# A change to a kernel

A Trainium2 kernel in raw Bass. Each change is traced through the code before it is run; then its result is given, and at the end why.

## The inputs

From the reference program:

~~~python
kernel_name = 'mk_adaln_ffn_d1_seqx_r2_4e7306'
~~~

The reference program's inputs, by name, type and shape:

~~~text
x: float32 [16, 512, 1024]
cond_1024: float32 [16, 512]
L0_cond_W3: float32 [512, 1024]
L0_cond_b3: float32 [1024]
L0_cond_W2: float32 [1024, 1024]
L0_cond_b2: float32 [1024]
L0_ffn_W_base: float32 [1024, 1024]
L0_ffn_b_base: float32 [1024]
L0_ffn_A_s: float32 [1024, 16]
L0_ffn_B_s: float32 [16, 1024]
L0_ffn_A_r: float32 [6, 1024, 16]
L0_ffn_B_r: float32 [6, 16, 1024]
L0_ffn_W_router: float32 [1024, 6]
L0_ffn_b_router: float32 [6]
~~~

## The kernel

This version passes the check below. Parts that the changes do not touch are left out, as marked.

~~~python
from contextlib import ExitStack
import concourse.bass as bass
from concourse import mybir
F32 = mybir.dt.float32
F32R = mybir.dt.float32r
ALU = mybir.AluOpType
ACT = mybir.ActivationFunctionType
AX = mybir.AxisListType
P = 128
NPROD = 7
H = 4
G11, G22, G12, G21 = range(4)
ONTO = (2, 3, 4, 6)
BATCH_OF = {G11: 0, G21: 0, G12: 1, G22: 1}
HALF_OF = {G11: 0, G21: 1, G12: 0, G22: 1}
C11, C12, C22, C21 = range(4)
GB, GA = range(2)
Q11, Q12, Q21, Q22 = range(4)
def adaln_ffn(nc, xT, condT, w3, w2, b2, wbase, bbase, acat, bcat, brouter, outT, E, R):
    NB, K, _, T = xT.shape
    NP = NB // 2
    D = K * P
    QK = w3.shape[1]
    AC = P
    assert E + (E + 1) * R <= AC
    TT = T // P
    HALF = K // 2
    OPS = NPROD * H
    LAST = NP - 1
    ALL = 2 * NP
    y_dram = nc.dram_tensor("y_scratch", (NB, K, P, T), F32, kind="Internal").ap()
    hw_dram = nc.dram_tensor("hw_scratch", (NB, AC, T), F32, kind="Internal").ap()
    logits_dram = nc.dram_tensor("logits_scratch", (NB, E, T), F32, kind="Internal").ap()
    gates_dram = nc.dram_tensor("gates_scratch", (NB, E, T), F32, kind="Internal").ap()
    with ExitStack() as ctx:
        def sb(name, shape, dt=F32, stack=ctx):
            return stack.enter_context(nc.sbuf_tensor(name, shape, dt))
        def sem(name):
            return ctx.enter_context(nc.semaphore(name))
        act_hi = sb("act_hi", [P, 2 * H, T], F32R)
        act_lo = sb("act_lo", [P, 2 * H, T], F32R)
        src = sb("src", [P, 4 * H, T])
# ... lines 43 to 50 left out
        early = ExitStack()
        sb("early_pad0", [P, 3 * H, T], F32, early)
        w3_raw = sb("w3_raw", [P, 2, QK, D // 2], F32, early)
        r11 = sb("r11", [P, H, T], F32, early)
        r12 = sb("r12", [P, H, T], F32, early)
        sb("early_pad1", [P, 3 * H, T], F32, early)
        qrow = sb("qrow", [NB, D], F32, early)
        zeros = sb("zeros", [P, T], mybir.dt.bfloat16, early)
        cond_b3 = sb("cond_b3", [P, QK * NB + K], F32, early)
        cond_sb = cond_b3[:, 0:QK * NB].rearrange("p (k b) -> p k b", b=NB)
        b3_sb = cond_b3[:, QK * NB:QK * NB + K]
        early.close()
        early = ExitStack()
# ... lines 64 to 71 left out
        early = ExitStack()
# ... lines 73 to 77 left out
        stage1 = ExitStack()
# ... lines 79 to 83 left out
        ties = sb("ties", [P, TT, E, E], F32, stage1)
        sb("pad7", [P, T - 2 * TT * E * E], F32, stage1)
        b2_sb = sb("b2_sb", [P, K], F32, stage1)
        q1 = sb("q1", [P, K, NB], F32, stage1)
        qn = sb("qn", [P, K, NB], F32, stage1)
        vsum = sb("vsum", [P, 4 * H], F32, stage1)
        shift = sb("shift", [P, 4 * H], F32, stage1)
        shift2 = sb("shift2", [P, H], F32, stage1)
        ident = sb("ident", [P, P], F32, stage1)
        sb("pad8", [P, T - K - 2 * K * NB - 9 * H - P], F32, stage1)
        h_sb.append(sb("h_a", [AC, T], F32, stage1))
        grow = sb("grow", [AC, T], F32, stage1)
        br_sb = sb("br_sb", [P, E], F32, stage1)
# ... lines 97 to 105 left out
        stage1 = ExitStack()
# ... lines 107 to 122 left out
        ps = ctx.enter_context(nc.psum_tensor("ps", [P, 8, T], F32))
        Z_BANK = 4
        H_BANK = {GA: 6, GB: 7}
        Q_BANK, QT_BANK, WARM_BANK = 4, 6, 0
        q_tok = [ps[:, QT_BANK + h, 0:HALF * NB].rearrange("p (m b) -> p m b", b=NB) for h in range(2)]
        warm_set = sem("warm_set")
        cond_loaded = sem("cond_loaded")
        bias_loaded = sem("bias_loaded")
        w3_loaded = [sem(f"w3_loaded{n}") for n in range(2 * QK)]
        w2_loaded = [sem(f"w2_loaded{n}") for n in range(3 * H)]
        q_sum = sem("q_sum")
        q_copied = sem("q_copied")
        q_turned = sem("q_turned")
        q_biased = sem("q_biased")
        q_ready = sem("q_ready")
        first_hi_done = sem("first_hi_done")
# ... lines 139 to 149 left out
        const_step = sem("const_step")
        grow_set = sem("grow_set")
        x_loaded = [sem(f"x_loaded{t}") for t in range(4 * H)]
        first_sum = sem("first_sum")
        first_mean = sem("first_mean")
        first_x1 = sem("first_x1")
        x_scaled = {q: sem(f"x_scaled{q}") for q in (G11, G22, G21)}
        shift_made = [sem(f"shift_made{q}") for q in ("a1", "b2", "t1", "a2")]
        shift2_made = sem("shift2_made")
# ... lines 159 to 217 left out
        last_half_stored = sem("last_half_stored")
        def slot(g, n, k):
            return H * ((g + n) % 2) + k
        def op_no(g, n, k):
            return OPS * g + H * n + k + 1
        def used_no(g, n, k):
            return (H - 1) * (NPROD * g + n) + k + 1
        def group_no(g, n, j):
            return OPS * g + H * n + j + 1
        def four(g, j):
            return H * g + j + 1
        def scaled_no(i, q, k):
            return H * (i - (q == G11)) + k + 1
        def y_no(i, c, j):
            return 4 * H * i + H * c + j + 1
        def gate_no(i, w):
            return 2 * i + w + 1
        def loads(g, q, n=0):
            if g < NP:
                return 16 * (g + 1)
            return 16 * (NP + {G11: 1, G21: 1, G12: 3, G22: 2}[q] * (g - NP) + n + 1)
        tile = lambda q, k: H * q + k
        STEPS = 10
        WB_ORDER = (0, 1, 3, 2, 4, 5, 6)
# ... lines 242 to 244 left out
        def _(sp):
            def load_x(i, q, k):
                sp.dma_start(src[:, tile(q, k), :], xT[2 * i + BATCH_OF[q], H * HALF_OF[q] + k]
                             ).then_inc(x_loaded[tile(q, k)], 16)
            def load_y(p, q, k):
                if q == G11:
# ... lines 251 to 257 left out
                sp.dma_start(src[:, tile(q, k), :], y_dram[2 * p + BATCH_OF[q], H * HALF_OF[q] + k]
                             ).then_inc(x_loaded[tile(q, k)], 16)
            def load_next(i, q, k):
                if i < LAST:
                    load_x(i + 1, q, k)
                else:
                    load_y(0, q, k)
            def load_w3(h, k):
                sp.dma_start(w3_raw[:, h, k], w3[h, k]).then_inc(w3_loaded[h * QK + k], 16)
            def load_w2(q, raw, k):
                sp.dma_start(raw[:, k, :], w2[q // 2, H * (q % 2) + k]).then_inc(w2_loaded[H * min(q, Q21) + k], 16)
            def load_quadrant(out, q, done):
                first = K * (q // 2) + H * (q % 2)
                sp.dma_start(out, wbase[first:first + H].rearrange("k p w -> p k w")).then_inc(done, 16)
            def store_logits(i, w):
                sp.wait_ge(h_copied, gate_no(i, w))
                sp.dma_start(logits_dram[2 * i + (w == GB)], h_sb[w][0:E, :]).then_inc(logits_stored, 16)
            def load_logits(i, w):
                n = gate_no(i, w)
                sp.wait_ge(logits_stored, 16 * n)
                if n > 1:
                    sp.wait_ge(exp_done, n - 1)
                sp.dma_start(logits[:], logits_dram[2 * i + (w == GB)].rearrange("e (p t) -> p e t", t=TT)
                             ).then_inc(logits_loaded, 16)
            def store_gates(i, w):
                sp.wait_ge(gates_ready, gate_no(i, w))
                sp.dma_start(gates_dram[2 * i + (w == GB)].rearrange("e (p t) -> p e t", t=TT), wtok[:]
                             ).then_inc(gates_stored, 16)
# ... lines 286 to 295 left out
            def store_hw(i, w):
                sp.wait_ge(hw_ready, gate_no(i, w))
                sp.dma_start(hw_dram[2 * i + (w == GB)], h_sb[w][:]).then_inc(hw_stored[w], 16)
            load_w3(0, 0)
            load_w3(0, 2)
            load_w3(1, 0)
            load_x(0, G11, 0)
            load_w3(1, 2)
            for k in range(1, H):
                load_x(0, G11, k)
                load_w2(Q11, r11, k)
            for k in range(H):
                load_x(0, G21, k)
                load_w2(Q12, r12, k)
            for k in range(H):
# ... lines 311 to 320 left out
            def store_c11(i, j):
                sp.wait_ge(relu_done, four(i, j))
                sp.dma_start(y_dram[2 * i, j], buf1[:, j, :]).then_inc(buf1_stored[j], 16)
# ... lines 324 to 397 left out
            def load_ha(p):
                if p == 0:
                    sp.wait_ge(y_used, y_no(LAST, C21, H - 1))
                else:
                    sp.wait_ge(bank_done, group_no(NP + p - 1, 6, H - 1))
                sp.wait_ge(hw_stored[GA], 16 * (p + 1))
                sp.dma_start(ha_raw[:], hw_dram[2 * p]).then_inc(ha_loaded, 16)
            def load_hb(p):
                if p > 0:
                    sp.wait_ge(bank_done, group_no(NP + p - 1, 5, H - 1))
                    sp.wait_ge(hw_stored[GB], 16 * (p + 1))
                else:
                    sp.wait_ge(hw_stored[GB], 16 * NP)
                sp.dma_start(hb_raw[:], hw_dram[2 * p + 1]).then_inc(hb_loaded, 16)
            def load_hd(p):
                if p > 0:
                    sp.wait_ge(lr_lo_done, 3 * p)
                else:
                    sp.wait_ge(c21_done, four(LAST, H - 1))
                sp.dma_start(hd[:], hw_dram[2 * p]).then_inc(hd_loaded, 16)
# ... lines 418 to 490 left out
                sp.wait_ge(buf3_stored[j], 16 * ALL)
        @block.gpsimd
        def _(pool):
            nc.gpsimd.memset(ident[:], 0.0).then_inc(const_step, 1)
            nc.gpsimd.memset(earlier[:], 0.0).then_inc(const_step, 1)
            nc.gpsimd.memset(grow[:], 1.0).then_inc(grow_set, 1)
            pool.wait_ge(grow_set, 1)
            nc.gpsimd.memset(grow[0:E, :], 0.0).then_inc(grow_set, 1)
            pool.wait_ge(const_step, 2)
            nc.gpsimd.affine_select(out=ident[:], in_=ident[:], compare_op=ALU.not_equal, fill=1.0, base=0,
                                    pattern=[[-1, P]], channel_multiplier=1).then_inc(const_step, 1)
            for e in range(1, E):
                nc.gpsimd.memset(earlier[:, e, 0:e], 1.0).then_inc(const_step, 1)
            def shift_of(i, q, ks=range(H)):
                for k in ks:
                    if q == G12:
                        pool.wait_ge(t1_made, four(i, k))
                    else:
                        pool.wait_ge(x_scaled[q], scaled_no(i, q, k))
                at = slice(H * q + ks[0], H * q + ks[0] + len(ks))
                nc.gpsimd.tensor_scalar(shift[:, at], vsum[:, at], 1.0 / T, None,
                                        ALU.mult).then_inc(shift_made[q], len(ks))
            def shift2_of(i, ks=range(H)):
                k = ks[-1]
                pool.wait_ge(shift_made[G22], four(i, k))
                pool.wait_ge(shift_made[G12], four(i, k))
                nc.gpsimd.tensor_tensor(shift2[:, ks[0]:k + 1], shift[:, H * G22 + ks[0]:H * G22 + k + 1],
                                        shift[:, H * G12 + ks[0]:H * G12 + k + 1], ALU.subtract
                                        ).then_inc(shift2_made, len(ks))
            def w2_high(n, raw, k):
                nc.gpsimd.tensor_copy(w_hi[:, n, k, :], raw[:, k, :]).then_inc(w2_hi_done, 1)
            for k in range(H):
                pool.wait_ge(w2_loaded[H * Q12 + k], 16)
                w2_high(1, r12, k)
            for k in range(H):
                shift_of(0, G21, (k,))
            for k in range(H):
                shift_of(0, G22, (k,))
            for k in range(H):
                shift_of(0, G12, (k,))
                shift2_of(0, (k,))
            for i in range(1, NP):
                shift_of(i, G22)
                shift_of(i, G11)
                shift_of(i, G12)
                shift2_of(i)
                shift_of(i, G21)
        @block.scalar
        def _(act):
            def x_scale(i, q, k):
                t = tile(q, k)
                act.wait_ge(x_loaded[t], 16 * (i + 1))
                if i == 0:
                    act.wait_ge(q_ready, 1 + HALF_OF[q])
                nc.scalar.activation(src[:, t, :], src[:, t, :], ACT.Identity,
                                     scale=qn[:, H * HALF_OF[q] + k, 2 * i + BATCH_OF[q]:2 * i + BATCH_OF[q] + 1],
                                     accum_out=vsum[:, t:t + 1]).then_inc(x_scaled[q], 1)
            def free(g, n, k):
                if k < H - 1:
                    act.wait_ge(op_used, used_no(g, n, k) - 2 * (H - 1))
                else:
                    act.wait_ge(bank_done, group_no(g, n, H - 1) - 2 * H)
            def high(g, n, k, first=False):
                func, source, shifted = ACT.Copy, src, False
                if n == 2:
                    source, t = buf3, k
                else:
                    q = {0: G11, 1: G21, 3: G12, 4: G22, 5: G11, 6: G21}[n]
                    t = tile(q, k)
                if n == 2:
                    act.wait_ge(t2_made, four(g, k))
                elif n == 5:
                    act.wait_ge(t3_made, four(g, k))
                elif n == 6:
                    act.wait_ge(t4_made, four(g, k))
                elif g < NP:
                    act.wait_ge(shift_made[q], four(g - (n == 0), k))
                    shifted = True
                elif n == 3:
                    act.wait_ge(t1_made, four(g, k))
                else:
                    act.wait_ge(x_loaded[t], loads(g, q))
                    func = ACT.Copy if n == 0 else ACT.Relu
                if not first:
                    free(g, n, k)
                if shifted:
                    nc.scalar.activation(act_hi[:, slot(g, n, k), :], source[:, t, :], ACT.Identity,
                                         bias=shift[:, t:t + 1]).then_inc(hi_done, 1)
                else:
                    nc.scalar.activation(act_hi[:, slot(g, n, k), :], source[:, t, :], func).then_inc(hi_done, 1)
# ... lines 581 to 605 left out
            def copy_u2(g, j):
                act.wait_ge(bank_done, group_no(g, 2, j))
                if g > 0:
                    act.wait_ge(buf2_stored[j], 16 * g)
                if 0 < g <= NP:
                    act.wait_ge(y_used, y_no(g - 1, C21, j))
                nc.scalar.activation(buf2[:, j, :], ps[:, j, :], ACT.Copy).then_inc(u2_copied, 1)
            def copy_u4(g, j):
                act.wait_ge(bank_done, group_no(g, 3, j))
                if g == 0:
                    nc.scalar.activation(src[:, tile(G12, j), :], ps[:, j, :], ACT.Copy).then_inc(u4_copied, 1)
                    return
                act.wait_ge(t4_made, four(g, j))
                act.wait_ge(t3_made, four(g, j))
                act.wait_ge(lo_done, op_no(g, 2, j))
                nc.scalar.activation(buf3[:, j, :], ps[:, j, :], ACT.Copy).then_inc(u4_copied, 1)
            def relu(i, j):
                act.wait_ge(c11_done, four(i, j))
                nc.scalar.activation(buf1[:, j, :], buf1[:, j, :], ACT.Relu).then_inc(relu_done, 1)
            def c12(i, j):
                act.wait_ge(bank_done, group_no(i, 4, j))
                act.wait_ge(buf1_stored[j], 16 * (2 * i + 1))
                act.wait_ge(y_used, y_no(i, C11, j))
                nc.scalar.activation(buf1[:, j, :], ps[:, j, :], ACT.Relu, bias=b2_sb[:, j:j + 1]
                                     ).then_inc(c12_done, 1)
            def copy_h(i, w):
                act.wait_ge(y_used, y_no(i, C22 if w == GB else C21, H - 1))
                if i > 0:
                    act.wait_ge(hw_stored[w], 16 * i)
                nc.scalar.activation(h_sb[w][:], ps[0:AC, H_BANK[w], :], ACT.Copy).then_inc(h_copied, 1)
            def exponent(i, w):
                act.wait_ge(shift_ready, gate_no(i, w))
                nc.scalar.activation(ex[:], logits[:], ACT.Exp).then_inc(exp_done, 1)
            def first_hi(k):
                act.wait_ge(first_x1, k + 1)
                act.wait_ge(first_mean, k + 1)
                nc.scalar.activation(act_hi[:, slot(0, 0, k), :], src[:, tile(G11, k), :], ACT.Identity,
                                     bias=shift[:, tile(G11, k):tile(G11, k) + 1]).then_inc(hi_done, 1)
            def first_w2(k):
                act.wait_ge(w2_loaded[H * Q11 + k], 16)
                nc.scalar.activation(w_hi[:, 0, k, :], r11[:, k, :], ACT.Copy).then_inc(first_hi_done, 1)
            def first_total(k):
                t = tile(G11, k)
                act.wait_ge(x_loaded[t], 16)
                nc.scalar.activation(act_lo[:, slot(0, 1, k), :], src[:, t, :], ACT.Copy,
                                     accum_out=vsum[:, t:t + 1]).then_inc(first_sum, 1)
            act.dma_start(cond_b3[:], condT).then_inc(cond_loaded, 16)
            act.dma_start(w3_raw[:, 0, 1], w3[0, 1]).then_inc(w3_loaded[1], 16)
            act.dma_start(w3_raw[:, 0, 3], w3[0, 3]).then_inc(w3_loaded[3], 16)
            act.dma_start(w3_raw[:, 1, 1], w3[1, 1]).then_inc(w3_loaded[QK + 1], 16)
            act.dma_start(r11[:, 0, :], w2[0, 0]).then_inc(w2_loaded[H * Q11], 16)
            act.dma_start(w3_raw[:, 1, 3], w3[1, 3]).then_inc(w3_loaded[QK + 3], 16)
            first_total(0)
            first_w2(0)
            first_hi(0)
            first_total(1)
            first_w2(1)
            act.wait_ge(q_sum, 2)
            nc.scalar.activation(qrow[:, D // 2:D], ps[0:NB, Q_BANK + 1, :], ACT.Copy).then_inc(q_copied, 1)
            first_total(2)
            first_hi(1)
            first_w2(2)
            first_total(3)
            first_hi(2)
            first_w2(3)
            x_scale(0, G21, 0)
            first_hi(3)
            for k in range(1, H):
                x_scale(0, G21, k)
                high(0, 1, k - 1, True)
# ... lines 676 to 680 left out
            def sum_high(n, raw, k):
                act.wait_ge(s2_made if n == 2 else s1_made, k + 1)
                nc.scalar.activation(w_hi[:, n, k, :], raw[:, k, :], ACT.Copy
                                     ).then_inc(s2_hi_done if n == 2 else s1_hi_done, 1)
# ... lines 685 to 690 left out
            act.wait_ge(a_loaded, 16)
            nc.scalar.activation(a_hi[:], a_raw[:], ACT.Copy).then_inc(a_hi_made, 1)
            act.wait_ge(bias_loaded, 16 * 3)
            def wb_high(n, k):
# ... lines 695 to 707 left out
            def s3_high(k):
                act.wait_ge(s3_made, k + 1)
                nc.scalar.activation(w_hi[:, 5, k, :], r21[:, k, :], ACT.Copy).then_inc(s3_hi_done, 1)
# ... lines 711 to 831 left out
            def lr_high_a(p):
                act.wait_ge(ha_loaded, 16 * (p + 1))
                if p > 0:
                    act.wait_ge(bank_done, group_no(NP + p - 1, 6, H - 1))
                nc.scalar.activation(ha_hi[:], ha_raw[:], ACT.Copy).then_inc(lr_hi_done, 1)
# ... lines 837 to 843 left out
            def lr_high_d(p):
                act.wait_ge(hd_made, p + 1)
                act.wait_ge(lr_done, four(p, H - 1))
                nc.scalar.activation(ha_hi[:], hd[:], ACT.Copy).then_inc(lr_hi_done, 1)
# ... lines 848 to 904 left out
        @block.vector
        def _(dve):
            def condition(h):
                part = q1[:, h * HALF:(h + 1) * HALF, :]
                scaled = qn[:, h * HALF:(h + 1) * HALF, :]
                bias = b3_sb[:, h * HALF:(h + 1) * HALF].unsqueeze(2).to_broadcast([P, HALF, NB])
                dve.wait_ge(q_turned, h + 1)
                nc.vector.tensor_tensor(part, q_tok[h], bias, ALU.add).then_inc(q_biased, 1)
                dve.wait_ge(q_biased, 2 * h + 1)
                nc.vector.tensor_scalar(scaled, part, 0.0, float(T), ALU.max, ALU.mult).then_inc(q_biased, 1)
                nc.vector.tensor_scalar(part, part, 0.0, None, ALU.max).then_inc(q_ready, 1)
            def first_w2_low(k):
                dve.wait_ge(first_hi_done, k + 1)
                nc.vector.tensor_tensor(w_lo[:, 0, k, :], r11[:, k, :], w_hi[:, 0, k, :].bitcast(F32),
                                        ALU.subtract).then_inc(w2_lo_done, 1)
            def w2_low(n, raw, ks=range(H)):
                for k in ks:
                    if n == 4:
                        dve.wait_ge(s4_hi_done, k + 1)
                    elif n == 5:
                        dve.wait_ge(s3_hi_done, k + 1)
                    elif n == 6:
                        dve.wait_ge(a22_hi_done, k + 1)
                    elif n == 1:
                        dve.wait_ge(w2_hi_done, k + 1)
                    else:
                        dve.wait_ge(s2_hi_done if n == 2 else s1_hi_done, k + 1)
                    nc.vector.tensor_tensor(w_lo[:, n, k, :], raw[:, k, :], w_hi[:, n, k, :].bitcast(F32),
                                            ALU.subtract).then_inc(w2_lo_done, 1)
            def low(g, n, k):
                s = slot(g, n, k)
                if n == 2:
                    source = buf3[:, k, :]
                else:
                    t = tile({0: G11, 1: G21, 3: G12, 4: G22, 5: G11, 6: G21}[n], k)
                    source = src[:, t, :]
                dve.wait_ge(hi_done, op_no(g, n, k))
                if g < NP and n in (0, 1, 3, 4):
                    nc.vector.scalar_tensor_tensor(act_lo[:, s, :], source, shift[:, t:t + 1],
                                                   act_hi[:, s, :].bitcast(F32), ALU.add,
                                                   ALU.subtract).then_inc(lo_done, 1)
                elif g >= NP and n in (1, 4):
                    nc.vector.scalar_tensor_tensor(act_lo[:, s, :], source, 0.0, act_hi[:, s, :].bitcast(F32),
                                                   ALU.max, ALU.subtract).then_inc(lo_done, 1)
                else:
                    nc.vector.tensor_tensor(act_lo[:, s, :], source, act_hi[:, s, :].bitcast(F32),
                                            ALU.subtract).then_inc(lo_done, 1)
            def t1(g, k):
                t, a = tile(G12, k), tile(G11, k)
                if g < NP:
                    dve.wait_ge(x_loaded[t], 16 * (g + 1))
                    if g > 0:
                        dve.wait_ge(x_scaled[G11], scaled_no(g, G11, k))
                    nc.vector.scalar_tensor_tensor(src[:, t, :], src[:, t, :], qn[:, k, 2 * g + 1:2 * g + 2],
                                                   src[:, a, :], ALU.mult, ALU.subtract,
                                                   accum_out=vsum[:, t:t + 1]).then_inc(t1_made, 1)
                else:
                    dve.wait_ge(x_loaded[t], loads(g, G12))
                    dve.wait_ge(x_loaded[a], loads(g, G11))
                    nc.vector.tensor_tensor(src[:, t, :], src[:, t, :], src[:, a, :], ALU.subtract
                                            ).then_inc(t1_made, 1)
            def t2(g, k):
# ... lines 967 to 976 left out
                else:
                    dve.wait_ge(x_loaded[tile(G22, k)], loads(g, G22))
                    nc.vector.scalar_tensor_tensor(buf3[:, k, :], src[:, tile(G22, k), :], 0.0,
                                                   src[:, tile(G12, k), :], ALU.max, ALU.subtract).then_inc(t2_made, 1)
            def t3(g, k):
                t = tile(G11, k)
# ... lines 983 to 998 left out
            def add_bank(bank, bias, buf, done):
                nc.vector.scalar_tensor_tensor(buf, ps[:, bank, :], bias, buf, ALU.add, ALU.add).then_inc(done, 1)
            def c11(g, j):
                dve.wait_ge(p0_copied, four(g, j))
                dve.wait_ge(bank_done, group_no(g, 1, j))
                bias = b2_sb if g < NP else bb_sb
                add_bank(Z_BANK + (j % 2 if g > 0 else j), bias[:, j:j + 1], buf1[:, j, :], c11_done)
# ... lines 1006 to 1015 left out
            def c21(g, j):
                dve.wait_ge(u2_copied, four(g, j))
                dve.wait_ge(bank_done, group_no(g, 6, j))
                bias = b2_sb if g < NP else bb_sb
                add_bank(j, bias[:, H + j:H + j + 1], buf2[:, j, :], c21_done)
# ... lines 1021 to 1055 left out
                def then_next(ins):
                    step[0] += 1
                    ins.then_inc(gate_step, 1)
                    dve.wait_ge(gate_step, STEPS * (n - 1) + step[0])
# ... lines 1060 to 1078 left out
            def gate_apply(i, w):
                n = gate_no(i, w)
                h = h_sb[w]
                dve.wait_ge(grow_loaded, 16 * E * n)
                nc.vector.tensor_tensor(h[:], h[:], grow[:], ALU.mult).then_inc(hw_ready, 1)
            nc.vector.memset(zeros[:], 0.0).then_inc(warm_set, 1)
            dve.wait_ge(q_sum, 1)
            nc.vector.tensor_copy(qrow[:, 0:D // 2], ps[0:NB, Q_BANK, :]).then_inc(q_copied, 1)
            dve.wait_ge(cond_loaded, 16)
            condition(0)
            def first_scale(k):
                t = tile(G11, k)
                dve.wait_ge(x_loaded[t], 16)
                dve.wait_ge(q_ready, 1)
                dve.wait_ge(first_sum, k + 1)
                nc.vector.tensor_scalar(src[:, t, :], src[:, t, :], qn[:, k, 0:1], None,
                                        ALU.mult).then_inc(first_x1, 1)
                nc.vector.tensor_tensor(shift[:, t:t + 1], vsum[:, t:t + 1], q1[:, k, 0:1],
                                        ALU.mult).then_inc(first_mean, 1)
            first_scale(0)
            first_w2_low(0)
            low(0, 0, 0)
            first_scale(1)
            for k in range(1, H):
                first_w2_low(k)
                if k < H - 1:
                    first_scale(k + 1)
                if k == 2:
                    condition(1)
                low(0, 0, k)
            for k in range(H):
                w2_low(1, r12, (k,))
                if k > 0:
                    low(0, 1, k - 1)
# ... lines 1113 to 1116 left out
            def sums(k):
                dve.wait_ge(w2_loaded[H * Q21 + k], 32)
                nc.vector.tensor_tensor(s12[:, k, :], r21[:, k, :], r22[:, k, :], ALU.add).then_inc(s1_made, 1)
                dve.wait_ge(s1_made, k + 1)
                nc.vector.tensor_tensor(s2[:, k, :], s12[:, k, :], r11[:, k, :], ALU.subtract).then_inc(s2_made, 1)
            sums(0)
            for k in range(H):
# ... lines 1124 to 1126 left out
                w2_low(2, s2, (k,))
                low(0, 2, k)
            dve.wait_ge(bias_loaded, 16 * 3)
            dve.wait_ge(const_step, 2 + E)
            def first_pair():
                for k in range(H):
                    w2_low(3, s12, (k,))
                    low(0, 3, k)
                c11(0, 0)
                c11(0, 1)
                for k in range(H):
                    dve.wait_ge(s2_made, k + 1)
                    dve.wait_ge(w2_lo_done, H + k + 1)
                    nc.vector.tensor_tensor(r12[:, k, :], r12[:, k, :], s2[:, k, :], ALU.subtract).then_inc(s4_made, 1)
                for k in range(H):
                    w2_low(4, r12, (k,))
                    low(0, 4, k)
                dve.wait_ge(a_hi_made, 1)
                nc.vector.tensor_tensor(a_lo[:], a_raw[:], a_hi[:].bitcast(F32), ALU.subtract).then_inc(a_made, 1)
                c11(0, 2)
                c11(0, 3)
                t3(0, 0)
                t3(0, 1)
                y_low(0, C11, 0)
                for k in range(H):
                    nc.vector.tensor_tensor(r21[:, k, :], r11[:, k, :], r21[:, k, :], ALU.subtract).then_inc(s3_made, 1)
                w2_low(5, r21, (0, 1))
                y_low(0, C11, 1)
                t3(0, 2)
                t3(0, 3)
                w2_low(5, r21, (2, 3))
                y_low(0, C11, 2)
                for j in range(H):
                    low(0, 5, j)
                y_low(0, C11, 3)
                for j in range(H):
                    t4(0, j)
                y_low(0, C12, 0)
                c22(0, 0)
                y_low(0, C12, 1)
                c22(0, 1)
                w2_low(6, r22)
                low(0, 6, 0)
                low(0, 6, 1)
                y_low(0, C12, 2)
                low(0, 6, 2)
                low(0, 6, 3)
                c22(0, 2)
                y_low(0, C12, 3)
                c22(0, 3)
            def wb_low(n, k):
                dve.wait_ge(wb_hi_done, wb_no(n, k))
                nc.vector.tensor_tensor(w_lo[:, n, k, :], wl_raw[:, 2 if n == 3 else n, k, :],
                                        w_hi[:, n, k, :].bitcast(F32), ALU.subtract).then_inc(wb_lo_done, 1)
            def wb_sum_1(k):
                dve.wait_ge(wl_loaded[2], 16)
                dve.wait_ge(wh_loaded[2], 16)
                nc.vector.tensor_tensor(wl_raw[:, 2, k, :], wl_raw[:, 2, k, :], wh_raw[:, 2, k, :],
                                        ALU.add).then_inc(wb_s1, 1)
            def wb_sum_2(k):
                dve.wait_ge(wb_lo_done, wb_no(3, k))
                dve.wait_ge(wh_loaded[2], 32)
                nc.vector.tensor_tensor(wl_raw[:, 2, k, :], wl_raw[:, 2, k, :], wh_raw[:, 2, k, :],
                                        ALU.subtract).then_inc(wb_s2, 1)
            def wb_sum_4(k):
                dve.wait_ge(wb_s2, k + 1)
                dve.wait_ge(wl_loaded[4], 16)
                nc.vector.tensor_tensor(wl_raw[:, 4, k, :], wl_raw[:, 4, k, :], wl_raw[:, 2, k, :],
                                        ALU.subtract).then_inc(wb_s4, 1)
            def wb_sum_3(k):
                dve.wait_ge(wl_loaded[5], 16)
                dve.wait_ge(wh_loaded[5], 16)
                nc.vector.tensor_tensor(wl_raw[:, 5, k, :], wl_raw[:, 5, k, :], wh_raw[:, 5, k, :],
                                        ALU.subtract).then_inc(wb_s3, 1)
# ... lines 1201 to 1292 left out
            def lr_low_a(p):
                dve.wait_ge(lr_hi_done, 3 * p + 1)
                nc.vector.tensor_tensor(ha_lo[:], ha_raw[:], ha_hi[:].bitcast(F32),
                                        ALU.subtract).then_inc(lr_lo_done, 1)
# ... lines 1297 to 1304 left out
            def lr_low_d(p):
                dve.wait_ge(lr_hi_done, 3 * p + 3)
                nc.vector.tensor_tensor(ha_lo[:], hd[:], ha_hi[:].bitcast(F32), ALU.subtract).then_inc(lr_lo_done, 1)
            def c11_add_low(p, j):
                dve.wait_ge(c11_done, four(NP + p, j))
                dve.wait_ge(lr_done, four(p, j))
                nc.vector.tensor_tensor(buf1[:, j, :], ps[:, Z_BANK + j % 2, :], buf1[:, j, :],
                                        ALU.add).then_inc(c11_low, 1)
            def c11_add_x(p, j):
                dve.wait_ge(c11_low, four(p, j))
                dve.wait_ge(x_loaded[tile(G12, j)], loads(NP + p, G12, 1))
                nc.vector.tensor_tensor(buf1[:, j, :], src[:, tile(G12, j), :], buf1[:, j, :],
                                        ALU.add).then_inc(c11_out, 1)
            def c12_out(p, j):
                dve.wait_ge(bank_done, group_no(NP + p, 4, j))
                dve.wait_ge(x12_loaded[j], 16 * (p + 1))
                add_bank(j, bb_sb[:, j:j + 1], buf1[:, j, :], c12_done)
            def u4_add_x(p, j):
                dve.wait_ge(u4_copied, four(NP + p, j))
                dve.wait_ge(x_loaded[tile(G12, j)], loads(NP + p, G12, 2))
                nc.vector.tensor_tensor(buf3[:, j, :], src[:, tile(G12, j), :], buf3[:, j, :],
                                        ALU.add).then_inc(x22_added, 1)
            def u2_add_x(p, j):
                dve.wait_ge(u2_copied, four(NP + p, j))
                dve.wait_ge(x_loaded[tile(G22, j)], loads(NP + p, G22, 1))
                nc.vector.tensor_tensor(buf2[:, j, :], src[:, tile(G22, j), :], buf2[:, j, :],
                                        ALU.add).then_inc(x21_added, 1)
# ... lines 1332 to 1420 left out
            for h in range(2):
                part = slice(h * T // 2, (h + 1) * T // 2)
                nc.vector.scalar_tensor_tensor(buf2[:, H - 1, part], ps[:, H - 1, part], bb_sb[:, K - 1:K],
                                               buf2[:, H - 1, part], ALU.add, ALU.add).then_inc(c21_done, 1)
        @block.tensor
        def _(pe):
            def three(out, wh, wl, a_h, a_l, start, stop, onto=False):
                nc.tensor.matmul(out, wh, a_h, start=start, stop=False, skip_group_check=onto)
                nc.tensor.matmul(out, wh, a_l, start=False, stop=False, skip_group_check=onto)
                return nc.tensor.matmul(out, wl, a_h, start=False, stop=stop, skip_group_check=onto)
            def project(h, ks):
                for k in ks:
                    pe.wait_ge(w3_loaded[h * QK + k], 16)
                    mm = nc.tensor.matmul(ps[0:NB, Q_BANK + h, :], cond_sb[:, k, :], w3_raw[:, h, k, :],
                                          start=(k == 0), stop=(k == QK - 1))
                if k == QK - 1:
                    mm.then_inc(q_sum, 1)
            def turn(h):
                pe.wait_ge(q_copied, h + 1)
                for m in range(HALF):
                    cols = slice((h * HALF + m) * P, (h * HALF + m + 1) * P)
                    tr = nc.tensor.transpose(q_tok[h][:, m, :], qrow[:, cols], ident[0:NB, 0:NB])
                tr.then_inc(q_turned, 1)
            def warm(count):
                for _ in range(count):
                    nc.tensor.matmul(ps[:, WARM_BANK, :], zeros[:, 0:P], zeros[:], start=True, stop=True)
            pe.wait_ge(warm_set, 1)
            warm(6)
            pe.wait_ge(cond_loaded, 16)
            project(0, range(QK))
            project(1, (0,))
            pe.wait_ge(const_step, 3)
            turn(0)
            project(1, range(1, QK))
            warm(1)
            def bank_free(g, n, j):
                if n == 0:
                    if g > 0:
                        pe.wait_ge(c21_done, four(g - 1, j))
                elif n == 1:
                    if g == 0:
                        pe.wait_ge(q_ready, 2)
                    elif j >= 2:
                        pe.wait_ge(c11_done, four(g, j - 2))
                    elif g == 1:
                        pe.wait_ge(c11_done, H)
                    elif g <= NP:
                        pe.wait_ge(c11_done, four(g - 1, j + 2))
                    else:
                        pe.wait_ge(c11_low, four(g - NP - 1, j + 2))
                elif n == 2:
                    pe.wait_ge(p0_copied, four(g, j))
                elif n == 3:
                    pe.wait_ge(u2_copied, four(g, j))
                elif n == 4:
                    pe.wait_ge(u4_copied, four(g, j))
                elif n == 5:
                    pe.wait_ge(c12_done, four(g, j))
                else:
                    pe.wait_ge(c22_done, four(g, j))
            def group(g, n, j, low_rank=None):
                bank_free(g, n, j)
                bank = j if n != 1 else Z_BANK + j % 2
                cols = slice(j * P, (j + 1) * P)
                for k in range(H):
# ... lines 1486 to 1494 left out
                    if j == H - 1 and k < H - 1:
                        mm.then_inc(op_used, 1)
                if low_rank is not None:
                    f, count, hi, lo = low_rank
                    if j == 0:
                        pe.wait_ge(lr_lo_done, count)
                    cols = slice((H * f + j) * P, (H * f + j + 1) * P)
                    mm = three(ps[:, bank, :], low_hi[:, cols], low_lo[:, cols], hi[:, :], lo[:, :], False, True,
                               n in ONTO)
                mm.then_inc(bank_done, 1)
            def first_groups(n):
                onto = n in ONTO
                for k in range(H):
                    pe.wait_ge(lo_done, op_no(0, n, k))
                    pe.wait_ge(w2_lo_done, H * n + k + 1)
                    for j in range(H):
                        if k == 0:
# ... lines 1512 to 1516 left out
                        if k == H - 1:
                            mm.then_inc(bank_done, 1)
                    if k < H - 1:
                        mm.then_inc(op_used, 1)
                    if k == 0 and n == 0:
                        turn(1)
            def project_y(i, c, j):
                w = GA if c in (C11, C21) else GB
                f = j if c in (C11, C12) else H + j
                if f == 0:
                    if i > 0:
                        pe.wait_ge(h_copied, gate_no(i - 1, w))
                    else:
                        pe.wait_ge(c11_done, H_BANK[w] - Z_BANK + 1)
                pe.wait_ge(ylo_done, y_no(i, c, j))
                buf = {C11: buf1_lo, C12: buf1_lo, C22: buf3_lo, C21: buf2_lo}[c]
                s = (y_no(i, c, j) - 1) % 2
                cols = slice(f * AC, (f + 1) * AC)
                three(ps[0:AC, H_BANK[w], :], a_hi[:, cols], a_lo[:, cols], yhi[:, s, :], buf[:, j, :],
                      f == 0, f == K - 1).then_inc(y_used, 1)
# ... lines 1537 to 1595 left out
def kernel(x, cond_1024, L0_cond_W3, L0_cond_b3, L0_cond_W2, L0_cond_b2, L0_ffn_W_base, L0_ffn_b_base, L0_ffn_A_s,
# ... lines 1597 to 1601 left out
    x, cond, w3, b3, w2, b2, wbase, bbase, a_s, b_s, a_r, b_r, w_router, b_router = (
        np.asarray(a) for a in (x, cond_1024, L0_cond_W3, L0_cond_b3, L0_cond_W2, L0_cond_b2, L0_ffn_W_base,
                                L0_ffn_b_base, L0_ffn_A_s, L0_ffn_B_s, L0_ffn_A_r, L0_ffn_B_r, L0_ffn_W_router,
                                L0_ffn_b_router))
# ... lines 1606 to 1628 left out
    args = [nc.dram_tensor(n, a.shape, mb.dt.from_np(a.dtype), kind="ExternalInput").ap() for n, a in arrays.items()]
    out = nc.dram_tensor("outT", (nb, k, P, t), mb.dt.from_np(x.dtype), kind="ExternalOutput").ap()
# ... lines 1631 to 1634 left out
~~~

## The check

Each version is built for the chip and then run in the instruction-level simulator with its race detector on. The run must end, and the outputs must be finite and agree with the reference within bounds. A version can fail by a data race, a semaphore race, a deadlock, NaN or inf, wrong values, a read of memory that it has not written, or a refusal by the build. The simulator fills memory that was never written with NaN and refuses most reads of bytes that still belong to an earlier tile.

## Change 1, to the kernel above

~~~diff
--- before.py
+++ after.py
@@ -54,7 +54,6 @@
         r11 = sb("r11", [P, H, T], F32, early)
         r12 = sb("r12", [P, H, T], F32, early)
         sb("early_pad1", [P, 3 * H, T], F32, early)
-        qrow = sb("qrow", [NB, D], F32, early)
         zeros = sb("zeros", [P, T], mybir.dt.bfloat16, early)
         cond_b3 = sb("cond_b3", [P, QK * NB + K], F32, early)
         cond_sb = cond_b3[:, 0:QK * NB].rearrange("p (k b) -> p k b", b=NB)
@@ -84,13 +83,11 @@
         ties = sb("ties", [P, TT, E, E], F32, stage1)
         sb("pad7", [P, T - 2 * TT * E * E], F32, stage1)
         b2_sb = sb("b2_sb", [P, K], F32, stage1)
-        q1 = sb("q1", [P, K, NB], F32, stage1)
         qn = sb("qn", [P, K, NB], F32, stage1)
         vsum = sb("vsum", [P, 4 * H], F32, stage1)
         shift = sb("shift", [P, 4 * H], F32, stage1)
         shift2 = sb("shift2", [P, H], F32, stage1)
-        ident = sb("ident", [P, P], F32, stage1)
-        sb("pad8", [P, T - K - 2 * K * NB - 9 * H - P], F32, stage1)
+        sb("pad8", [P, T - K - K * NB - 9 * H], F32, stage1)
         h_sb.append(sb("h_a", [AC, T], F32, stage1))
         grow = sb("grow", [AC, T], F32, stage1)
         br_sb = sb("br_sb", [P, E], F32, stage1)
@@ -123,16 +120,14 @@
         ps = ctx.enter_context(nc.psum_tensor("ps", [P, 8, T], F32))
         Z_BANK = 4
         H_BANK = {GA: 6, GB: 7}
-        Q_BANK, QT_BANK, WARM_BANK = 4, 6, 0
-        q_tok = [ps[:, QT_BANK + h, 0:HALF * NB].rearrange("p (m b) -> p m b", b=NB) for h in range(2)]
+        WARM_BANK = HALF
+        q_banks = [ps[:, h * HALF:(h + 1) * HALF, 0:NB] for h in range(2)]
         warm_set = sem("warm_set")
         cond_loaded = sem("cond_loaded")
         bias_loaded = sem("bias_loaded")
         w3_loaded = [sem(f"w3_loaded{n}") for n in range(2 * QK)]
         w2_loaded = [sem(f"w2_loaded{n}") for n in range(3 * H)]
         q_sum = sem("q_sum")
-        q_copied = sem("q_copied")
-        q_turned = sem("q_turned")
         q_biased = sem("q_biased")
         q_ready = sem("q_ready")
         first_hi_done = sem("first_hi_done")
@@ -150,9 +145,9 @@
         const_step = sem("const_step")
         grow_set = sem("grow_set")
         x_loaded = [sem(f"x_loaded{t}") for t in range(4 * H)]
-        first_sum = sem("first_sum")
+        first_x_rest = sem("first_x_rest")
+        first_w2_rest = sem("first_w2_rest")
         first_mean = sem("first_mean")
-        first_x1 = sem("first_x1")
         x_scaled = {q: sem(f"x_scaled{q}") for q in (G11, G22, G21)}
         shift_made = [sem(f"shift_made{q}") for q in ("a1", "b2", "t1", "a2")]
         shift2_made = sem("shift2_made")
@@ -226,8 +221,8 @@
             return OPS * g + H * n + j + 1
         def four(g, j):
             return H * g + j + 1
-        def scaled_no(i, q, k):
-            return H * (i - (q == G11)) + k + 1
+        def scaled_no(i, k):
+            return H * i + k + 1
         def y_no(i, c, j):
             return 4 * H * i + H * c + j + 1
         def gate_no(i, w):
@@ -298,12 +293,17 @@
                 sp.dma_start(hw_dram[2 * i + (w == GB)], h_sb[w][:]).then_inc(hw_stored[w], 16)
             load_w3(0, 0)
             load_w3(0, 2)
+            sp.dma_start(src[0:P // 2, tile(G11, 0), :], xT[0, 0, 0:P // 2]).then_inc(x_loaded[tile(G11, 0)], 16)
+            sp.dma_start(r11[0:P // 2, 0, :], w2[0, 0, 0:P // 2]).then_inc(w2_loaded[H * Q11], 16)
             load_w3(1, 0)
-            load_x(0, G11, 0)
+            load_w2(Q11, r11, 1)
+            load_x(0, G11, 2)
             load_w3(1, 2)
-            for k in range(1, H):
-                load_x(0, G11, k)
+            load_w3(1, 3)
+            for k in range(2, H):
                 load_w2(Q11, r11, k)
+                if k + 1 < H:
+                    load_x(0, G11, k + 1)
             for k in range(H):
                 load_x(0, G21, k)
                 load_w2(Q12, r12, k)
@@ -491,14 +491,11 @@
                 sp.wait_ge(buf3_stored[j], 16 * ALL)
         @block.gpsimd
         def _(pool):
-            nc.gpsimd.memset(ident[:], 0.0).then_inc(const_step, 1)
             nc.gpsimd.memset(earlier[:], 0.0).then_inc(const_step, 1)
             nc.gpsimd.memset(grow[:], 1.0).then_inc(grow_set, 1)
             pool.wait_ge(grow_set, 1)
             nc.gpsimd.memset(grow[0:E, :], 0.0).then_inc(grow_set, 1)
-            pool.wait_ge(const_step, 2)
-            nc.gpsimd.affine_select(out=ident[:], in_=ident[:], compare_op=ALU.not_equal, fill=1.0, base=0,
-                                    pattern=[[-1, P]], channel_multiplier=1).then_inc(const_step, 1)
+            pool.wait_ge(const_step, 1)
             for e in range(1, E):
                 nc.gpsimd.memset(earlier[:, e, 0:e], 1.0).then_inc(const_step, 1)
             def shift_of(i, q, ks=range(H)):
@@ -506,7 +503,7 @@
                     if q == G12:
                         pool.wait_ge(t1_made, four(i, k))
                     else:
-                        pool.wait_ge(x_scaled[q], scaled_no(i, q, k))
+                        pool.wait_ge(x_scaled[q], scaled_no(i, k))
                 at = slice(H * q + ks[0], H * q + ks[0] + len(ks))
                 nc.gpsimd.tensor_scalar(shift[:, at], vsum[:, at], 1.0 / T, None,
                                         ALU.mult).then_inc(shift_made[q], len(ks))
@@ -542,6 +539,8 @@
                 act.wait_ge(x_loaded[t], 16 * (i + 1))
                 if i == 0:
                     act.wait_ge(q_ready, 1 + HALF_OF[q])
+                    if t == tile(G11, 0):
+                        act.wait_ge(first_x_rest, 16)
                 nc.scalar.activation(src[:, t, :], src[:, t, :], ACT.Identity,
                                      scale=qn[:, H * HALF_OF[q] + k, 2 * i + BATCH_OF[q]:2 * i + BATCH_OF[q] + 1],
                                      accum_out=vsum[:, t:t + 1]).then_inc(x_scaled[q], 1)
@@ -637,39 +636,27 @@
                 act.wait_ge(shift_ready, gate_no(i, w))
                 nc.scalar.activation(ex[:], logits[:], ACT.Exp).then_inc(exp_done, 1)
             def first_hi(k):
-                act.wait_ge(first_x1, k + 1)
                 act.wait_ge(first_mean, k + 1)
                 nc.scalar.activation(act_hi[:, slot(0, 0, k), :], src[:, tile(G11, k), :], ACT.Identity,
                                      bias=shift[:, tile(G11, k):tile(G11, k) + 1]).then_inc(hi_done, 1)
             def first_w2(k):
                 act.wait_ge(w2_loaded[H * Q11 + k], 16)
+                if k == 0:
+                    act.wait_ge(first_w2_rest, 16)
                 nc.scalar.activation(w_hi[:, 0, k, :], r11[:, k, :], ACT.Copy).then_inc(first_hi_done, 1)
-            def first_total(k):
-                t = tile(G11, k)
-                act.wait_ge(x_loaded[t], 16)
-                nc.scalar.activation(act_lo[:, slot(0, 1, k), :], src[:, t, :], ACT.Copy,
-                                     accum_out=vsum[:, t:t + 1]).then_inc(first_sum, 1)
             act.dma_start(cond_b3[:], condT).then_inc(cond_loaded, 16)
             act.dma_start(w3_raw[:, 0, 1], w3[0, 1]).then_inc(w3_loaded[1], 16)
             act.dma_start(w3_raw[:, 0, 3], w3[0, 3]).then_inc(w3_loaded[3], 16)
+            act.dma_start(src[P // 2:P, tile(G11, 0), :], xT[0, 0, P // 2:P]).then_inc(first_x_rest, 16)
+            act.dma_start(r11[P // 2:P, 0, :], w2[0, 0, P // 2:P]).then_inc(first_w2_rest, 16)
+            act.dma_start(src[:, tile(G11, 1), :], xT[0, 1]).then_inc(x_loaded[tile(G11, 1)], 16)
             act.dma_start(w3_raw[:, 1, 1], w3[1, 1]).then_inc(w3_loaded[QK + 1], 16)
-            act.dma_start(r11[:, 0, :], w2[0, 0]).then_inc(w2_loaded[H * Q11], 16)
-            act.dma_start(w3_raw[:, 1, 3], w3[1, 3]).then_inc(w3_loaded[QK + 3], 16)
-            first_total(0)
-            first_w2(0)
-            first_hi(0)
-            first_total(1)
-            first_w2(1)
-            act.wait_ge(q_sum, 2)
-            nc.scalar.activation(qrow[:, D // 2:D], ps[0:NB, Q_BANK + 1, :], ACT.Copy).then_inc(q_copied, 1)
-            first_total(2)
-            first_hi(1)
-            first_w2(2)
-            first_total(3)
-            first_hi(2)
-            first_w2(3)
-            x_scale(0, G21, 0)
-            first_hi(3)
+            for k in range(H):
+                x_scale(0, G11, k)
+                first_w2(k)
+                if k == H - 1:
+                    x_scale(0, G21, 0)
+                first_hi(k)
             for k in range(1, H):
                 x_scale(0, G21, k)
                 high(0, 1, k - 1, True)
@@ -905,14 +892,12 @@
         @block.vector
         def _(dve):
             def condition(h):
-                part = q1[:, h * HALF:(h + 1) * HALF, :]
-                scaled = qn[:, h * HALF:(h + 1) * HALF, :]
+                part = qn[:, h * HALF:(h + 1) * HALF, :]
                 bias = b3_sb[:, h * HALF:(h + 1) * HALF].unsqueeze(2).to_broadcast([P, HALF, NB])
-                dve.wait_ge(q_turned, h + 1)
-                nc.vector.tensor_tensor(part, q_tok[h], bias, ALU.add).then_inc(q_biased, 1)
-                dve.wait_ge(q_biased, 2 * h + 1)
-                nc.vector.tensor_scalar(scaled, part, 0.0, float(T), ALU.max, ALU.mult).then_inc(q_biased, 1)
-                nc.vector.tensor_scalar(part, part, 0.0, None, ALU.max).then_inc(q_ready, 1)
+                dve.wait_ge(q_sum, h + 1)
+                nc.vector.tensor_tensor(part, q_banks[h], bias, ALU.add).then_inc(q_biased, 1)
+                dve.wait_ge(q_biased, h + 1)
+                nc.vector.tensor_scalar(part, part, 0.0, float(T), ALU.max, ALU.mult).then_inc(q_ready, 1)
             def first_w2_low(k):
                 dve.wait_ge(first_hi_done, k + 1)
                 nc.vector.tensor_tensor(w_lo[:, 0, k, :], r11[:, k, :], w_hi[:, 0, k, :].bitcast(F32),
@@ -953,8 +938,7 @@
                 t, a = tile(G12, k), tile(G11, k)
                 if g < NP:
                     dve.wait_ge(x_loaded[t], 16 * (g + 1))
-                    if g > 0:
-                        dve.wait_ge(x_scaled[G11], scaled_no(g, G11, k))
+                    dve.wait_ge(x_scaled[G11], scaled_no(g, k))
                     nc.vector.scalar_tensor_tensor(src[:, t, :], src[:, t, :], qn[:, k, 2 * g + 1:2 * g + 2],
                                                    src[:, a, :], ALU.mult, ALU.subtract,
                                                    accum_out=vsum[:, t:t + 1]).then_inc(t1_made, 1)
@@ -1082,30 +1066,18 @@
                 dve.wait_ge(grow_loaded, 16 * E * n)
                 nc.vector.tensor_tensor(h[:], h[:], grow[:], ALU.mult).then_inc(hw_ready, 1)
             nc.vector.memset(zeros[:], 0.0).then_inc(warm_set, 1)
-            dve.wait_ge(q_sum, 1)
-            nc.vector.tensor_copy(qrow[:, 0:D // 2], ps[0:NB, Q_BANK, :]).then_inc(q_copied, 1)
             dve.wait_ge(cond_loaded, 16)
             condition(0)
-            def first_scale(k):
+            def first_shift(k):
                 t = tile(G11, k)
-                dve.wait_ge(x_loaded[t], 16)
-                dve.wait_ge(q_ready, 1)
-                dve.wait_ge(first_sum, k + 1)
-                nc.vector.tensor_scalar(src[:, t, :], src[:, t, :], qn[:, k, 0:1], None,
-                                        ALU.mult).then_inc(first_x1, 1)
-                nc.vector.tensor_tensor(shift[:, t:t + 1], vsum[:, t:t + 1], q1[:, k, 0:1],
+                dve.wait_ge(x_scaled[G11], scaled_no(0, k))
+                nc.vector.tensor_scalar(shift[:, t:t + 1], vsum[:, t:t + 1], 1.0 / T, None,
                                         ALU.mult).then_inc(first_mean, 1)
-            first_scale(0)
-            first_w2_low(0)
-            low(0, 0, 0)
-            first_scale(1)
-            for k in range(1, H):
+            for k in range(H):
+                first_shift(k)
                 first_w2_low(k)
-                if k < H - 1:
-                    first_scale(k + 1)
-                if k == 2:
-                    condition(1)
                 low(0, 0, k)
+            condition(1)
             for k in range(H):
                 w2_low(1, r12, (k,))
                 if k > 0:
@@ -1127,7 +1099,7 @@
                 w2_low(2, s2, (k,))
                 low(0, 2, k)
             dve.wait_ge(bias_loaded, 16 * 3)
-            dve.wait_ge(const_step, 2 + E)
+            dve.wait_ge(const_step, E)
             def first_pair():
                 for k in range(H):
                     w2_low(3, s12, (k,))
@@ -1431,28 +1403,21 @@
             def project(h, ks):
                 for k in ks:
                     pe.wait_ge(w3_loaded[h * QK + k], 16)
-                    mm = nc.tensor.matmul(ps[0:NB, Q_BANK + h, :], cond_sb[:, k, :], w3_raw[:, h, k, :],
-                                          start=(k == 0), stop=(k == QK - 1))
+                    for m in range(HALF):
+                        mm = nc.tensor.matmul(ps[:, h * HALF + m, 0:NB],
+                                              w3_raw[:, h, k, m * P:(m + 1) * P], cond_sb[:, k, :],
+                                              start=(k == 0), stop=(k == QK - 1))
                 if k == QK - 1:
                     mm.then_inc(q_sum, 1)
-            def turn(h):
-                pe.wait_ge(q_copied, h + 1)
-                for m in range(HALF):
-                    cols = slice((h * HALF + m) * P, (h * HALF + m + 1) * P)
-                    tr = nc.tensor.transpose(q_tok[h][:, m, :], qrow[:, cols], ident[0:NB, 0:NB])
-                tr.then_inc(q_turned, 1)
             def warm(count):
                 for _ in range(count):
                     nc.tensor.matmul(ps[:, WARM_BANK, :], zeros[:, 0:P], zeros[:], start=True, stop=True)
             pe.wait_ge(warm_set, 1)
-            warm(6)
+            warm(7)
             pe.wait_ge(cond_loaded, 16)
             project(0, range(QK))
+            warm(6)
             project(1, (0,))
-            pe.wait_ge(const_step, 3)
-            turn(0)
-            project(1, range(1, QK))
-            warm(1)
             def bank_free(g, n, j):
                 if n == 0:
                     if g > 0:
@@ -1518,8 +1483,8 @@
                             mm.then_inc(bank_done, 1)
                     if k < H - 1:
                         mm.then_inc(op_used, 1)
-                    if k == 0 and n == 0:
-                        turn(1)
+                    if n == 0 and k < 2:
+                        project(1, ((1,), (2, 3))[k])
             def project_y(i, c, j):
                 w = GA if c in (C11, C21) else GB
                 f = j if c in (C11, C12) else H + j
~~~

### Trace

**Step 1. The hunks, in order.**
- `early`: `qrow` goes, so `zeros` and `cond_b3` move down.
- `stage1`: `q1` and `ident` go, and `pad8` grows.
- PSUM: `Q_BANK`/`QT_BANK` go, `WARM_BANK = HALF`, and `q_banks` covers four banks per half, columns 0:NB.
- Semaphores: `q_copied`, `q_turned`, `first_sum`, `first_x1` go; `first_x_rest`, `first_w2_rest` come.
- `scaled_no` loses its `q` argument.
- SP loads: `src` tile 0 and `r11[:, 0]` are split by partitions, and the others reordered.
- Pool: the `ident` work goes; `const_step` waits change to 1.
- ACT: `x_scale` gains a `first_x_rest` wait, `first_w2` a `first_w2_rest` wait; `first_total` goes; a new start-up loop is written.
- DVE: `condition` works in place in `qn` and waits on `q_sum`; `t1` always waits on `x_scaled[G11]`; `first_shift` replaces `first_scale`; `condition(1)` moves behind the loop; `const_step` wait becomes E.
- PE: `project` writes output transposed, `turn` goes, the warm counts change, and `project(1, ...)` is spread through `first_groups(0)`.

**Step 2. Space.** The first dropped buffers hold K*NB + P columns in `stage1`. `pad8` goes from T - K - 2*K*NB - 9*H - P to T - K - K*NB - 9*H, which is exactly K*NB + P more. `h_a` and everything after it stay in place.

**Step 3. Does moving `cond_b3` down by D*4 bytes put it over a live buffer?** `early` is closed and later stacks reuse those addresses. The stacks at lines 64 to 83 are left out, so the buffer now sharing its bytes cannot be named. This stays open and carries no weight.

**Step 4. The loads.** For `w3_loaded`: SP raises (0,0), (0,2), (1,0), (1,2), (1,3); ACT raises (0,1), (0,3), (1,1). That is each of eight once. For `src` G11: tile 0 comes in halves, tile 1 from ACT, tile 2 from SP, and tile 3 from SP in the loop at k=2. For `r11`: row 0 in halves, row 1 from SP, rows 2 and 3 in the loop. Each half of tile 0 has its own semaphore, and the full 16 is awaited on both, which the Trainium skill gives as the meaning of landed data under "DMA: Bandwidth & Descriptors". Consumers of tile 0 in `x_scale` and of row 0 in `first_w2` wait on both. Loads are complete.

**Step 5. `const_step`.** One memset of `earlier` plus E-1 memsets gives E. `dve.wait_ge(const_step, E)` is reachable and needs all of them.

**Step 6. PSUM use of the projection.** With K = 8 (eight banks are taken by two `HALF` groups), HALF = 4. `project(0)` writes banks 0 to 3, `project(1)` banks 4 to 7; warm matmuls hit bank 4. The output is 128 partitions by NB, from `w3_raw[:, h, k, m*P:(m+1)*P]` (128 columns stationary) and `cond_sb[:, k, :]` (NB moving): it fits in one bank. Each m has its own bank, so a `start` at k=0 clears no neighbour's bits. The second `warm(6)` in bank 4 precedes `project(1, (0,))` on the same engine, and matmuls complete in program order. DVE reads banks 0 to 3 in `condition(0)` while PE writes banks 4 to 7: no shared bank.

**Step 7. Can `first_groups(0)` overwrite banks 0 to 3 while `condition(0)` reads them?** Its k=0 waits `lo_done` 1. That needs `hi_done` 1, which needs `first_mean` 1, then `x_scaled[G11]` 1, then `q_ready` 1, which is raised after `q_biased` 1, the PSUM read. The chain closes it.

**Step 8. `condition` in place.** The add writes `qn` half h and raises `q_biased` to h+1; the next op waits h+1 and raises `q_ready` by one. So `q_ready` reaches 1 from `condition(0)` and 2 only from `condition(1)`.

**Step 9. The first trips on ACT and DVE.** ACT k=0: `x_scale(0, G11, 0)` waits x tile 0, `q_ready` 1 (HALF_OF[G11] = 0) and `first_x_rest`; it raises `x_scaled[G11]` to 1. `first_w2(0)` raises `first_hi_done` to 1. `first_hi(0)` waits `first_mean` 1. DVE k=0: `first_shift(0)` waits `x_scaled[G11]` 1 and raises `first_mean`; `first_w2_low(0)` waits `first_hi_done` 1; `low(0, 0, 0)` waits `hi_done` 1. These trips run. Trips k=1 and k=2 are alike, ending with `hi_done` = 3 and `lo_done` = 3.

**Step 10. The last trip, k=3.** ACT runs `x_scale(0, G11, 3)`, then `first_w2(3)`, and then, because `k == H - 1`, `x_scale(0, G21, 0)` before `first_hi(3)`. That `x_scale` executes `act.wait_ge(q_ready, 1 + HALF_OF[q])`, and HALF_OF[G21] = 1, so it needs `q_ready` >= 2. Who supplies the second increment?

DVE at k=3 does `first_shift(3)` and `first_w2_low(3)`, both satisfied. Then comes `low(0, 0, 3)`: `dve.wait_ge(hi_done, op_no(0, 0, 3))`, where op_no = 0 + 0 + 3 + 1 = 4. `hi_done` stands at 3, and the fourth increment is `first_hi(3)` on ACT, behind the `q_ready` wait. `condition(1)`, the source of `q_ready` 2, stands after the DVE loop, so behind `low(0, 0, 3)`.

The cycle is: ACT waits `q_ready` 2, held by DVE's `condition(1)`; DVE waits `hi_done` 4, held by ACT's `first_hi(3)`.

**Step 11. Could anything else break the cycle?** `q_ready` is raised in `condition` alone among printed lines, and each call raises it by one. Other `hi_done` increments in ACT's stream (`high(0, 1, ...)`) come after `first_hi(3)`. PE finishes `project(1, (2, 3))` after k=1 and gives `q_sum` 2, but DVE is not waiting on that yet. The earlier order had `condition(1)` at `k == 2`, before `low(0, 0, 2)`, so `q_ready` 2 did not depend on `first_hi(3)`. The removed placement was what kept ACT's early `x_scale(0, G21, 0)` satisfiable.

**Step 12. Other places.** `t1` at g=0 waits `x_scaled[G11]` k+1, raised by the new G11 scaling, and `scaled_no(i, k)` counts from i=0 for every q, matching. `first_groups` (partly left out) has its waits on `lo_done` and `w2_lo_done` in print; at k=3 PE also stalls, on `lo_done` 4.

**Step 13. Weighing.** The deadlock follows from fixed program order on two in-order streams and holds on every schedule. The unresolved overlay of step 3 is only possible. The forecast is that the run stops with ACT at `q_ready` 2 and DVE at `hi_done` 4.

Verdict before the run: it deadlocks (chance of passing: 2 in 100).

### Result

The version deadlocked.

~~~text
DeadlockException: Deadlock detected!
simulate(): machine quiescent with 27 timeline(s) still parked — deadlock:
  core 0 I-1815: parked on SemWait { wait: SyncWait { sync_type: semaphore, id: 161, ant_name: Some("x_scaled3"), wait_mode: sem_ge_imm, wait_value: Some(1), wait_reg: None }, receive_overhead_ns: 35 }
  core 0 I-2050: parked on SemWait { wait: SyncWait { sync_type: semaphore, id: 125, ant_name: Some("q_ready"), wait_mode: sem_ge_imm, wait_value: Some(2), wait_reg: None }, receive_overhead_ns: 8 }
[cut]
~~~

## Trying a fix

Step 10 found this fault. The parked wait on `q_ready` 2 is `x_scale(0, G21, 0)`; the one on `x_scaled3` 1 is Pool's `shift_of(0, G21, (0,))`, a victim behind it. A repair must run `condition(1)` after `low(0, 0, 1)`, which `q_sum` 2 needs, and before `low(0, 0, 3)`.

~~~diff
--- before.py
+++ after.py
@@ -1077,6 +1077,7 @@
                 first_shift(k)
                 first_w2_low(k)
+                if k == H - 1:
+                    condition(1)
                 low(0, 0, k)
-            condition(1)
             for k in range(H):
                 w2_low(1, r12, (k,))
~~~

At k=3, `low(0, 0, 1)` has already let PE finish `project(1, (2, 3))`, so `q_sum` 2 arrives. `condition(1)` then raises `q_ready` to 2, ACT passes `x_scale(0, G21, 0)` and `first_hi(3)` supplies `hi_done` 4. No count or space total changes. The remaining risk is a fault hidden so far: `cond_b3` and `w3_raw` are read later than before, and left-out loads may reuse their bytes. That risk looks small. Chance of passing: 82 in 100.

The patched version passed the check.

The run confirms that with `condition(1)` ahead of `low(0, 0, 3)` the deadlock is gone; the patched version was not run on a chip. The patch cures the fault. It gives up the change's placement of `condition(1)` behind the loop, so `low(0, 0, 3)` now also stands behind `q_sum` 2. The try says that a repair must place `condition(1)` between `low(0, 0, 1)` and `low(0, 0, 3)`. That is too strict: moving `x_scale(0, G21, 0)` behind `first_hi(3)` on ACT would break this cycle with `condition(1)` left behind the loop. The old guard `if k == 2:` before `low(0, 0, 2)` would also break it (not run). The pass shows no fault from the later `cond_b3` and `w3_raw` reads.

## Why change 1 failed

The deciding rule is that an engine works through its own instructions in order, so a wait also holds back every increment behind it. It comes from the code's wait values and program order. The Trainium skill's page on debugging hangs lists unsatisfiable waits as a cause, so a chip would hang too (not run). Before the change, `if k == 2:` placed `condition(1)` ahead of `low(0, 0, 2)` and protected these lines.

The trace in hindsight. The forecast of a deadlock was right. Step 10 decided it, with step 11 excluding another source of `q_ready` and naming the former protection. The recount agrees: eight `w3_loaded` transfers, `const_step` ending at E, and `pad8` larger by K*NB + P. Step 3 rested on left-out stack lines. The patched version has the same lower `cond_b3`, so the check raises nothing there, which settles nothing about a chip. Step 12 touched the partly left-out `first_groups` but used its printed waits. The step 13 forecast of ACT at `q_ready` 2 fits the message, while DVE at `hi_done` 4 is in no printed line of it.

To carry over. When a step that raises a semaphore is moved later on one engine, check each wait on the other engines for the value that it supplies, and whether an instruction behind that wait feeds a wait that the step now stands behind.
